# A change to a kernel

A Trainium2 kernel in raw Bass. Each change is traced through the code before it is run; then its result is given, and at the end why.

## The inputs

From the reference program:

~~~python
kernel_name = 'mk_gnn_preln_d2_gnn_r8_59b4fa'
~~~

The reference program's inputs, by name, type and shape:

~~~text
x: float32 [6250, 128]
src: int32 [106250]
dst: int32 [106250]
edge_type_16: int32 [106250]
L0_gnn_W1: float32 [128, 128]
L0_gnn_b1: float32 [128]
L0_gnn_W2: float32 [128, 128]
L0_gnn_b2: float32 [128]
L1_gnn_edge_emb_W: float32 [16, 32]
L1_gnn_msg_W: float32 [128, 160]
L1_gnn_msg_b: float32 [128]
L1_gnn_upd_W: float32 [128, 128]
L1_gnn_upd_b: float32 [128]
L1_gnn_ln_g: float32 [128]
L1_gnn_ln_b: float32 [128]
~~~

## The kernel

This version passes the check below. Parts that the changes do not touch are left out, as marked.

~~~python
import concourse.bass as bass
from concourse import mybir
from contextlib import ExitStack
from collections import namedtuple
P = 128
C = 8
GE = C * P
GROUPS_STEP = 4
STEPS_MAIN = 13
BLOCK_C = GROUPS_STEP * C
GROUPS = 2 * STEPS_MAIN * GROUPS_STEP
Early = namedtuple("Early", "start v blocks groups first")
def gnn_program(nc, N, x, src, dst, first_dst, etype_cols, etype, W1T, b1, W2T, b2, embT, msgWT, msg_b,
                updWT, upd_b, ln_g, ln_b, out):
    fp32 = mybir.dt.float32
    fp16 = mybir.dt.float16
# ... lines 17 to 20 left out
    AX = mybir.AxisListType
    F = x.shape[1]
    TILES = x.shape[0] // P
    SPILL = 3
    BUCKETS = TILES + SPILL
# ... lines 26 to 28 left out
    NB = (B + 4, B + 4, B)
    OFF = (0, NB[0], NB[0] + NB[1])
    SORTED = max(NB)
    EXTRA = SORTED - B
    FIRST = tuple(n * GROUPS_STEP for n in NB)
    NG = tuple(GROUPS - f for f in FIRST)
    GOFF = (0, NG[0], NG[0] + NG[1])
    FIRST_GROUP = B * GROUPS_STEP
    BLOCK_COLS = SORTED * BLOCK_C
    WIN_G, WIN_B = P, 2 * P
    WINDOWS = TILES + 1
    COLS = WINDOWS * P + P
    UNITS = []
    while sum(map(len, UNITS)) < BUCKETS:
        at = sum(map(len, UNITS))
# ... lines 44 to 49 stand in the diff
    SLOTS = 3
    DIGIT = 16
    assert WIN_B == DIGIT * DIGIT
    STEPS = TILES // STEP
# ... lines 54 to 56 left out
    NEAR_SLOTS, RING = 3, 6
    PAIR_UNITS = []
    while sum(map(len, PAIR_UNITS)) < BUCKETS:
        at = sum(map(len, PAIR_UNITS))
        PAIR_UNITS.append(range(at, at + (4 if len(PAIR_UNITS) < 4 else 3)))
    PAIR = 2 * U
    PAIRED = NB[1] // 2 * PAIR
# ... lines 64 to 67 left out
    with ctx:
        def sb(name, shape, dt=fp32):
            return ctx.enter_context(nc.sbuf_tensor(name, shape, dt))
        def sem(name):
            return ctx.enter_context(nc.semaphore(name))
# ... lines 73 to 78 left out
        h2_tab = nc.dram_tensor("h2_tab", (P, TILES, F), fp32, kind="Internal").ap()
        near_tab = nc.dram_tensor("near_tab", (NB[0], P, BUCKETS, WIN_B), bf16, kind="Internal").ap()
        count_tab = nc.dram_tensor("count_tab", (TILES, P), fp32, kind="Internal").ap()
        src_tab = nc.dram_tensor("src_tab", (B, BUCKETS, P), bf16, kind="Internal").ap()
        type_tab = nc.dram_tensor("type_tab", (B, BUCKETS, P), bf16, kind="Internal").ap()
# ... lines 84 to 86 left out
        dst_all = sb("dst_all", [P, GROUPS * C], i32)
        base_all = sb("base_all", [P, GROUPS], i32)
# ... lines 89 to 94 stand in the diff
        slot_dst = sb("slot_dst", [P, B * BUCKETS])
        slot_src2 = [sb(f"slot_src2{k}", [P, BUCKETS, 2], bf16) for k in range(2)]
        slot_dst2 = [sb(f"slot_dst2{k}", [P, BUCKETS, 2], bf16) for k in range(2)]
        rel_pairs = sb("rel_pairs", [P, GROUPS * C - PAIRS_FROM, 2], bf16)
        rel_last = sb("rel_last", [P, EXTRA * BLOCK_C])
        far_block = sb("far_block", [P, EXTRA * BLOCK_C])
        far_group = sb("far_group", [P, EXTRA * BLOCK_C])
# ... lines 102 to 149 left out
        cnt = x_or_cnt[:, :]
# ... lines 151 to 172 left out
            def take(shape, dt=fp32, size=4):
                a, at[0] = carve(region, at[0], shape, dt, size)
                return a
            return take
        region_a = sb("region_a", [P, 6300])
        take = carver(region_a)
        dst_hot = [take([P, J, WIN_B], bf16, 2) for _ in range(2)]
        dst_hot.append(src_in_all[:, :].rearrange("p (j f) -> p j f", f=WIN_B))
        near = [take([P, J, WIN_B], bf16, 2) for _ in range(NEAR_SLOTS)]
        BC = BLOCK_C
# ... lines 183 to 185 left out
        sort_small = take([P, 4, BC])
        split_codes = [take([P, 2 * BC, 2], fp16, 2) for _ in range(2)]
        slot_pairs = take([P, BC, 2], fp16, 2)
        rel_i = take([P, 3, BC], i32)
# ... lines 190 to 192 left out
        take = carver(region_a)
        near_in = [take([P, 2 * len(PAIR_UNITS[0]) * WIN_B], bf16, 2) for _ in range(RING)]
        take = carver(region_a)
        dst_hot_f = [take([P, J, WIN_B]) for _ in range(2)]
        messages = [take([P, J, F]) for _ in range(2)]
        take = carver(region_a)
        hslot = [take([P, n, F]) for _, n in HALVES]
        rslot = [take([P, n, F]) for _, n in HALVES]
        take = carver(region_a)
        wide = HALVES[0][1]
        h_u = [take([P, wide, F]) for _ in range(SLOTS)]
        r_u = [take([P, wide, F]) for _ in range(SLOTS)]
        o_u = [take([P, wide, F]) for _ in range(SLOTS)]
        take = carver(region_a)
        h_t, r_t, o_t = ([take([P, wide, F]) for _ in range(4)] for _ in range(3))
# ... lines 208 to 220 stand in the diff
        h_e = [take([P, wide, F]) for _ in range(2)]
        r_e = h_e
        h2_e = [take([P, wide, F]) for _ in range(2)]
        o_e = [take([P, wide, F]) for _ in range(2)]
        turned = [take([P, wide * P]) for _ in range(2)]
        parts_e = [take([P, wide, K3 * F], bf16, 2) for _ in range(2)]
        btypes_in = [take([P, J * P], bf16, 2) for _ in range(2)]
        take = carver(region_b)
        types_in = [take([P, GE], i32) for _ in range(2)]
        types_hot = [take([P, GE], bf16, 2) for _ in range(2)]
# ... lines 231 to 239 stand in the diff
        bsum_ps = [[banks[:, k, 0:WIN_B] for k in own] for own in ((1, 3), (1, 4), (1, 1))]
        pair_ps = [banks[:, k, 0:2 * WIN_B].rearrange("p (b f) -> p b f", f=WIN_B) for k in (1, 4)]
        spill_ps = [banks[:, k, 0:2 * WIN_B].rearrange("p (b f) -> p b f", f=WIN_B) for k in (5, 6)]
        bcnt_ps = banks[:, 2, 0:WIN_B]
        code_T_ps = banks[0:BUCKETS, 2, 256:512]
        digits_ps = banks[0:DIGIT, 2, 0:DIGIT]
        before_ps = banks[:, 2, 64:64 + TP]
        table_ps = banks[:, 2, 128:128 + 2 * BUCKETS]
# ... lines 248 to 265 left out
        consts = sem("consts")
        cleared = sem("cleared")
        dve_step = sem("dve_step")
# ... lines 269 to 294 left out
        near_stored = sems("near_stored", NEAR_SLOTS)
        near_loaded = sems("near_loaded", RING)
# ... lines 297 to 303 stand in the diff
        block_counted = sem("block_counted")
        coded_ready = sem("coded_ready")
# ... lines 306 to 363 left out
        again_stored = sem("again_stored")
        EDGE_LOADS = 4 * 16
# ... lines 366 to 372 stand in the diff
        FB_ALL = GROUPS * WINDOWS
        FB_ADDS = GROUPS * (3 * WINDOWS + 1)
# ... lines 375 to 383 left out
        class Steps:
            def __init__(self, eng):
                self.eng, self.base, self.n = eng, 0, 0
            def done(self, ins):
                ins.then_inc(dve_step, 1)
                self.n += 1
            def wait(self):
                self.eng.wait_ge(dve_step, self.base + self.n)
# ... lines 392 to 431 left out
        def early_units(layer):
            half = node_of(FIRST[layer])
# ... lines 434 to 510 left out
        def _(sp):
            sp.dma_start(src_all[:, :], src).then_inc(edges_in, 16)
            sp.dma_start(dst_all[:, :], dst).then_inc(edges_in, 16)
            sp.dma_start(base_all[:, :], first_dst.partition_broadcast(P)).then_inc(edges_in, 16)
            sp.dma_start(far[:, 0:BLOCK_COLS].bitcast(i32), etype_cols[:, 0:BLOCK_COLS]).then_inc(edges_in, 16)
# ... lines 516 to 522 left out
            sp.wait_ge(cleared, 4)
# ... lines 524 to 584 left out
            def load_unit(b, u):
                slots = len(UNITS[u]) * P
                for tab_, to in ((src_tab, src_in), (type_tab, btypes_in)):
                    sp.dma_start(to[u % 2][:, 0:slots],
                                 tab_[bass.ds(b, 1), UNITS[u][0]:UNITS[u][-1] + 1, :].rearrange("a t s -> a (t s)")
                                 .broadcast_to([P, slots])).then_inc(src_loaded[u % 2], 16)
# ... lines 591 to 714 left out
        def _(pool):
            def iota(to, pattern, base, mult):
                nc.gpsimd.iota(to, pattern, base=base, channel_multiplier=mult,
                               allow_small_or_imprecise_dtypes=True).then_inc(consts, 1)
# ... lines 719 to 723 left out
            iota(tile_row[:, :], [[1, TP]], 0, 0)
            iota(part_no[:, :], [[0, 1]], 0, 1)
            iota(part_i[:, 0:1], [[0, 1]], 0, 1)
            nc.gpsimd.memset(ones_b[:, :], 1.0).then_inc(consts, 1)
            nc.gpsimd.memset(eps[:, :], EPS).then_inc(consts, 1)
            nc.gpsimd.memset(ones[:, :], 1.0).then_inc(consts, 1)
            nc.gpsimd.memset(below[:, :], 1.0).then_inc(cleared, 1)
# ... lines 731 to 737 stand in the diff
                                    base=0, pattern=[[-1, P]], channel_multiplier=1).then_inc(consts, 1)
            nc.gpsimd.affine_select(out=below[:, :], in_=below[:, :], compare_op=ALU.is_gt, fill=0.0,
                                    base=0, pattern=[[1, P]], channel_multiplier=-1).then_inc(consts, 1)
# ... lines 741 to 744 left out
            def clear_sums(layer):
# ... lines 746 to 753 left out
                nc.gpsimd.memset(agg[:, TILES * P:], 0.0).then_inc(sums_cleared, 1)
# ... lines 755 to 764 left out
            def gather(layer, to, cols, done):
                for c in range(C):
                    nc.gpsimd.indirect_dma_start(
                        out=to[:, c, :], out_offset=None, in_=tab[layer],
                        in_offset=bass.IndirectOffsetOnAxis(ap=cols[:, c:c + 1], axis=0)).then_inc(done, 16)
# ... lines 770 to 785 left out
            for layer in range(LAYERS):
                to = rows_f if layer == 2 else rows
                for k in range(NG[layer]):
# ... lines 789 to 802 left out
                    if this.n == 1:
                        for h in range(2):
                            pool.wait_ge(h_ready[h], 2 * STEPS)
                        nc.gpsimd.memset(cnt, 0.0).then_inc(sums_cleared, 1)
# ... lines 807 to 825 left out
        def _(act):
# ... lines 827 to 837 left out
            def first_parts(i, h, layer, what, value):
                what.then_inc(h_ready[h], 1)
                act.wait_ge(h_ready[h], i * 2 + (layer * 2 * STEPS + 1))
                nc.scalar.activation(htab[:, tiles(i, h), part(0)], value[h], ACT.Copy).then_inc(h_ready[h], 1)
            x_tiles = lambda j, t: xres[:, t, :]
            def make_rows():
                act.wait_ge(code_T_stored, 32 * B)
                for v in range(NV + 1):
# ... lines 846 to 854 left out
                    if v > 0:
                        act.wait_ge(rows_scaled, v)
                        nc.scalar.activation(htab[:, in_unit(v - 1), part(0)], h_u[(v - 1) % SLOTS][:, 0:len(tiles_of(v - 1)), :],
                                             ACT.Copy).then_inc(first_part, 1)
# ... lines 859 to 874 left out
            def source_turned(i):
# ... lines 876 to 880 left out
                nc.scalar.activation(turned[i % 2][:, 0:n], ps[:, 0:n], ACT.Copy).then_inc(turn_read, 1)
            def source_products(i):
# ... lines 883 to 888 left out
                nc.scalar.activation(o_of(i)[:, 0:n, :], ps[:, 0:n, :], ACT.Copy).then_inc(y_read, 1)
# ... lines 890 to 892 left out
            def source_first(i):
# ... lines 894 to 897 left out
                nc.scalar.activation(parts_of(i)[:, :, part(0)], o_of(i)[:, 0:n, :], ACT.Copy).then_inc(first_part, 1)
            def source_second(i):
                n = len(tiles_of(ORDER[1][i]))
                act.wait_ge(rest_made, NV + i + 1)
                nc.scalar.activation(parts_of(i)[:, :, part(1)], r_of(i)[:, 0:n, :], ACT.Copy).then_inc(second_part, 1)
# ... lines 903 to 915 left out
            def sources_again():
                for i, e in enumerate(EARLY[1]):
# ... lines 918 to 925 left out
                    nc.scalar.activation(turned[0][:, 0:n * P], early_turn_ps[:, 0:n * P], ACT.Copy).then_inc(again, 1)
                    act.wait_ge(again, first + 16)
                    nc.scalar.activation(o_e[0][:, 0:n, :], early_y_ps[:, 0:n, :], ACT.Copy).then_inc(again, 1)
                    act.wait_ge(again, first + 17)
                    nc.scalar.activation(parts_e[0][:, 0:n, part(0)], o_e[0][:, 0:n, :], ACT.Copy).then_inc(again, 1)
                    act.wait_ge(again, first + 19)
                    nc.scalar.activation(parts_e[0][:, 0:n, part(1)], r_e[0][:, 0:n, :], ACT.Copy).then_inc(again, 1)
# ... lines 933 to 968 left out
            def tail_last():
                for s in range(NE[2], NV + 1):
                    if s < NV:
# ... lines 972 to 992 stand in the diff
                    act.wait_ge(unit_summed, n - NEAR_SLOTS + 1)
                    act.wait_ge(near_stored[slot], 16 * (n // NEAR_SLOTS))
                for h, (at, most) in enumerate(NEAR_HALVES):
                    own = min(most, m - at)
                    act.wait_ge(near_built, 2 * n + h + 1)
                    nc.scalar.activation(near[slot][:, at:at + own, :], near_ps[h][:, 0:own, :], ACT.Copy)\
                        .then_inc(near_made, 1)
            for layer in range(LAYERS):
                def step(b, first):
                    c = Count(act, layer, b, first)
# ... lines 1003 to 1010 stand in the diff
                            continue
                        early_last(b * U + u)
# ... lines 1013 to 1041 left out
        def _(pe):
# ... lines 1043 to 1054 left out
            def window_count(s):
                for c in range(C):
                    mm(cnt_ps[0], ones_b[:, :], hot_b[s][:, c, :], c == 0, c == C - 1)
# ... lines 1058 to 1061 left out
            def sort_before(n):
                pe.wait_ge(in_tile_ready, n)
# ... lines 1064 to 1071 left out
            def sort_turn(n):
                pe.wait_ge(consts, CONSTS)
# ... lines 1074 to 1085 left out
            def block_count(b):
# ... lines 1087 to 1089 left out
                mm(bcnt_ps, ones[0:DIGIT, :], spread.rearrange("p a b -> p (a b)")).then_inc(block_counted, 1)
            def row_tile(first, t):
                return t if t < TILES else bass.ds(first + (t - TILES), 1)
            def near_build(n, h):
                u, slot = n % U, n % 3
# ... lines 1095 to 1118 left out
            def pick(c, u, j):
                t, slots = UNITS[u][j], slice(j * P, (j + 1) * P)
                left = src_hot[u % 2][:, slots]
# ... lines 1122 to 1159 left out
            pe.wait_ge(consts, CONSTS)
# ... lines 1161 to 1167 left out
            for layer in range(LAYERS):
# ... lines 1169 to 1192 left out
                def loaded_unit(n, firsts):
# ... lines 1194 to 1197 left out
                    to, from_ = pair_ps[pair % 2], near_slot(n)
# ... lines 1199 to 1214 left out
                def step(b, first):
# ... lines 1216 to 1222 left out
                    for u in range(U):
# ... lines 1224 to 1264 left out
                        if layer == 2 and unit_at(k) is not None:
                            i, half = unit_at(k)
# ... lines 1267 to 1290 left out
                with pe.If(far_n > 0):
                    def fb_group(g, first):
# ... lines 1293 to 1295 left out
                        def fb_window(w, first):
                            if layer == 2:
                                pe.wait_ge(fb_msgs, g + 1)
                            else:
# ... lines 1300 to 1306 stand in the diff
                    if layer > 0:
                        for i, e in enumerate(EARLY[layer]):
# ... lines 1309 to 1342 left out
                for v in range(NV):
# ... lines 1344 to 1349 left out
                    if v == 1:
                        pe.wait_ge(count_rows_in, 32)
                        pe.wait_ge(rinv_ready, 1)
                        mm(degree_ps[:, SOON:], count_rows[:, :], ident[0:TILES, SOON:TILES]).then_inc(degree_done, 1)
        @block.vector
        def _(dve):
            steps = Steps(dve)
            V = nc.vector
            def chained(*instructions):
                for make in instructions:
                    steps.done(make())
                    steps.wait()
# ... lines 1362 to 1367 left out
            def mean_and_var():
                steps.wait()
# ... lines 1370 to 1372 left out
                steps.wait()
# ... lines 1374 to 1376 left out
                steps.wait()
                V.scalar_tensor_tensor(out=var[:, :], in0=var[:, :], scalar=1.0 / F, in1=std[:, :],
                                       op0=ALU.mult, op1=ALU.add).then_inc(stats_ready, 1)
            def make_norm(k):
                dve.wait_ge(std_ready, k + 1)
                chained(lambda: V.reciprocal(rstd[k][:, :], std[:, :]))
                V.scalar_tensor_tensor(out=nmr[k][:, :], in0=mean[:, :], scalar=-1.0, in1=rstd[k][:, :],
                                       op0=ALU.mult, op1=ALU.mult).then_inc(norm_ready, 1)
            def rests(i, layer, value, first=False):
                for h in range(2):
# ... lines 1387 to 1389 left out
                    V.tensor_tensor(rslot[h], value[h], htab[:, tiles(i, h), part(0)], ALU.subtract).then_inc(rest_h[h], 1)
# ... lines 1391 to 1406 left out
            int_a, int_b = (spare_rows[:, k * BLOCK_COLS:(k + 1) * BLOCK_COLS].bitcast(i32) for k in range(2))
            float_c = rows[1][:, :, :].rearrange("p c f -> p (c f)").bitcast(fp32)[:, 0:BLOCK_COLS]
            types_i = far[:, 0:BLOCK_COLS].bitcast(i32)
            block_src, block_rel = src_all[:, 0:BLOCK_COLS], rel[:, 0:BLOCK_COLS]
            extra = slice(B * BC, SORTED * BC)
            by_block = lambda a: a.rearrange("p (n c) -> p n c", c=BC)
            first_of_block = lambda a: a[:, FIRST_GROUP:FIRST_GROUP + EXTRA * GROUPS_STEP]\
                .rearrange("p (n g) -> p n g", g=GROUPS_STEP)[:, :, 0:1].broadcast_to([P, EXTRA, BC])
# ... lines 1415 to 1427 stand in the diff
                    chained(lambda: V.tensor_tensor(int_a, int_a, int_b, ALU.add),
                            lambda: V.tensor_copy(codes[:, 0, :], int_a))
                elif k == 2:
                    chained(lambda: V.tensor_tensor(per_group(rel), per_group(dst_all),
                                                    base_all[:, :].unsqueeze(2).broadcast_to([P, GROUPS, C]), ALU.subtract))
                elif k == 3:
                    chained(lambda: V.tensor_single_scalar(float_c, block_rel, 0.0, op=ALU.is_ge),
                            lambda: V.scalar_tensor_tensor(out=float_c, in0=block_rel, scalar=float(WIN_B - 1), in1=float_c,
                                                           op0=ALU.is_le, op1=ALU.mult))
                elif k == 4:
# ... lines 1438 to 1441 left out
                elif k == 5:
                    chained(lambda: V.tensor_tensor(by_block(float_c[:, 0:EXTRA * BC]), by_block(dst_all[:, extra]),
# ... lines 1444 to 1446 left out
                        lambda: V.scalar_tensor_tensor(out=float_c[:, 0:EXTRA * BC], in0=rel_last[:, :], scalar=float(WIN_B - 1),
                                                       in1=float_c[:, 0:EXTRA * BC], op0=ALU.is_le, op1=ALU.mult),
                        lambda: V.scalar_tensor_tensor(out=codes[:, 1, extra], in0=rel_last[:, :], scalar=1.0,
                                                       in1=float_c[:, 0:EXTRA * BC], op0=ALU.add, op1=ALU.mult))
                else:
                    V.tensor_copy(rel_pairs[:, :, :], rel[:, PAIRS_FROM:].unsqueeze(2)
                                  .broadcast_to([P, GROUPS * C - PAIRS_FROM, 2])).then_inc(edges_read, 1)
            twos = lambda a: a.rearrange("p i (k two) -> p i k two", two=2)
            def of_pairs(to, numbers, pairs, op):
                n, size = to.shape[1], to.shape[2]
                return V.tensor_tensor(twos(to), twos(numbers), pairs.unsqueeze(2).broadcast_to([P, n, size // 2, 2]), op)
            by_tile = lambda row: row.unsqueeze(1).broadcast_to([P, T, BC])
            every = lambda row, n: row[:, :].unsqueeze(1).broadcast_to([P, n, row.shape[1]])
            def sort_tiles(b):
# ... lines 1461 to 1502 stand in the diff
                                         .broadcast_to([P, 2 * BC, 2])))
            def make_digit_hot(b):
                if b > 0:
                    dve.wait_ge(digits_done, b)
                steps.wait()
                of_pairs(digit_hot, columns_b[:, 0:DIGIT].unsqueeze(1).broadcast_to([P, 2 * BC, DIGIT]), digit_pairs,
                         ALU.is_equal).then_inc(digit_hot_ready, 1)
            def make_spread(b):
                dve.wait_ge(digits_done, b + 1)
                if b > 0:
                    dve.wait_ge(block_counted, b)
                V.tensor_tensor(spread, digits_ps.unsqueeze(1).broadcast_to([DIGIT, DIGIT, DIGIT]), digit_mask[:, :, :], ALU.mult)\
# ... lines 1515 to 1531 stand in the diff
                    steps.done(V.scalar_tensor_tensor(out=slot_pairs, in0=pair(spill), scalar=float(-P), in1=pair(rank),
                                                      op0=ALU.mult, op1=ALU.add))
                    steps.wait()
                    own = dve.value_load(first_tile[0:1, bass.ds(b * GROUPS_STEP, 1)], min_val=0, max_val=TILES - SPILL)
# ... lines 1536 to 1542 stand in the diff
                for at in range(0, BC, C):
                    last = of_pairs(slot_hot[:, at:at + C, :], every(columns1_h, C), slot_pairs[:, at:at + C, :], ALU.is_equal)
                last.then_inc(coded_ready, 1)
            def sort_slots(b, n):
                dve.wait_ge(table_done, n)
                M = BUCKETS
                if b < B:
                    steps.done(V.tensor_copy(slot_dst[:, b * M:(b + 1) * M], table_ps[:, M:2 * M]))
                steps.done(V.tensor_copy(slot_dst2[b % 2][:, :, :], table_ps[:, M:2 * M].unsqueeze(2).broadcast_to([P, M, 2])))
# ... lines 1552 to 1578 left out
            def make_hots(n):
                b, u = divmod(n, U)
                slot, m = n % 3, len(UNITS[u])
# ... lines 1582 to 1584 left out
                if u == 0:
                    steps.wait()
# ... lines 1587 to 1590 left out
            dve.wait_ge(consts, CONSTS)
# ... lines 1592 to 1599 left out
            own = None
            sort_first(1)
# ... lines 1602 to 1611 stand in the diff
                    sort_ranks(0)
                elif i == 4:
                    own = sort_codes(0, 0)
                if i < STEPS:
                    third_parts(i, 0)
            sort_codes(0, 1, own)
# ... lines 1618 to 1620 left out
            types_of_rows(0)
            types_of_rows(1)
# ... lines 1623 to 1629 stand in the diff
                                       cols.unsqueeze(2).broadcast_to([P, C, P]), ALU.is_equal)
            all_of = lambda row, v: row[:, :].unsqueeze(1).broadcast_to([P, len(tiles_of(v)), F])
            def add_sum(to, ps, t):
                return V.scalar_tensor_tensor(out=to, in0=ps, scalar=rinv[:, t:t + 1], in1=to, op0=ALU.mult, op1=ALU.add)
            def add_b2(v):
                for t in tiles_of(v):
                    last = V.scalar_tensor_tensor(out=xres[:, t, :], in0=b2_all[:, :], scalar=has[:, t:t + 1],
                                                  in1=xres[:, t, :], op0=ALU.mult, op1=ALU.add)
# ... lines 1638 to 1641 left out
            def unit_stats(i):
                v = ORDER[1][i]
                dve.wait_ge(products_done, NV + i + 1)
                steps.wait()
# ... lines 1646 to 1666 left out
            def unit_moments(layer, i):
                own = in_unit(ORDER[layer][i])
                steps.wait()
                steps.done(spread_of(own))
                steps.wait()
                steps.done(squares_of(own))
                steps.wait()
# ... lines 1674 to 1720 left out
            def rows_again():
                for i, e in enumerate(EARLY[1]):
# ... lines 1723 to 1749 left out
                    V.tensor_tensor(r_e[0][:, 0:n, :], o_e[0][:, 0:n, :], parts_e[0][:, 0:n, part(0)], ALU.subtract).then_inc(again, 1)
# ... lines 1751 to 1767 left out
            def last_scaled(i):
# ... lines 1769 to 1771 left out
                V.tensor_tensor(z_e[i % 3][:, 0:n, :], z_e[i % 3][:, 0:n, :], all_of(g_all, v), ALU.mult).then_inc(z_scaled, 1)
# ... lines 1773 to 1785 left out
            def last_again():
                for i, e in enumerate(EARLY[2]):
# ... lines 1788 to 1811 left out
                    V.tensor_tensor(z[:, 0:n, :], z[:, 0:n, :], all_of(g_all, e.v), ALU.mult).then_inc(again, 1)
# ... lines 1813 to 1815 left out
            def far_edges(piece):
# ... lines 1817 to 1820 left out
                if piece == 0:
                    steps.wait()
# ... lines 1823 to 1826 left out
                    steps.wait()
# ... lines 1828 to 1846 left out
                elif piece == 3:
                    own, beyond = mask[:, 0:EXTRA * BC], spare[:, 0:EXTRA * BC]
# ... lines 1849 to 1867 left out
                else:
                    dve.wait_ge(limits_made, 1)
                    base, low, high = (mask[:, k * GROUPS:(k + 1) * GROUPS] for k in range(3))
# ... lines 1871 to 1877 left out
                    V.tensor_single_scalar(far_one[:, :], far_max[:, 0:1], 0.0, op=ALU.is_ge).then_inc(far_ready, 1)
            now = (NB[0] - B) * BC
            far_n = None
            for layer in range(LAYERS):
                def window_add(at, size, ps, cps, groups, blocks, added, counted, spill=None):
                    base = dve.value_load(base_all[0:1, bass.ds(at, 1)], min_val=0, max_val=N)
# ... lines 1884 to 1891 left out
                    if layer == 0:
# ... lines 1893 to 1896 left out
                        V.tensor_tensor(cnt[:, window], cnt[:, window], cps, ALU.add).then_inc(counted, 1)
                def group_add(k, blocks):
                    this = Group(layer, k)
                    dve.wait_ge(summed[this.ring], this.done)
                    slot = this.slot if layer else 0
                    window_add(this.g, WIN_G, sum_ps[slot], cnt_ps[slot], this.n, blocks, group_added, group_counted)
                    if layer == 2 and unit_at(k) is not None:
                        i, half = unit_at(k)
# ... lines 1905 to 1909 left out
                def block_add(b, groups):
# ... lines 1911 to 1917 left out
                    spill = spill_ps[b // 2 % 2][:, b % 2, :] if layer == 1 and b * U < PAIRED else None
# ... lines 1919 to 1922 left out
                def main(b, first):
# ... lines 1924 to 1961 left out
                    def sort_step(u):
                        if u == 0:
                            if b == 0:
                                sort_own()
                                sort_ranks(1)
                            if b + 1 < SORTED:
                                owns.append(sort_codes(b + 1, 0))
                            make_digit_hot(b)
                        elif u == 1:
                            if b < B:
                                sort_turned(b, b + 1, 32 * b if b else None)
                            if b + 1 < SORTED:
                                sort_codes(b + 1, 1, owns[-1])
                            if b + 2 < SORTED:
                                sort_tiles(b + 2)
                        elif u == 2 and b + 1 < SORTED:
                            sort_hot()
                        elif u == 3 and b + 1 < NB[0]:
                            digits_of(b + 1)
                        elif u == 5:
                            if b + 1 < SORTED:
                                dve.wait_ge(table_done, b + 2)
                            if b + 2 < SORTED:
                                sort_first(b + 3)
                            make_spread(b)
# ... lines 1987 to 1995 stand in the diff
                        if b == NB[0] - 1 and u >= 3:
                            far_edges(u - 3)
# ... lines 1998 to 2035 left out
                owns = []
# ... lines 2037 to 2045 left out
                if layer == 0:
                    dve.wait_ge(far_known, 1)
# ... lines 2048 to 2053 stand in the diff
                    def fb_group(g, first):
                        V.tensor_copy(fb_idx_cols[:, :], src_all[:, bass.ds(g * C, C)]).then_inc(fb_idx, 1)
                        if layer == 2:
                            dve.wait_ge(fb_types_in, g * 16 + 16)
                            make_types_hot(0).then_inc(fb_types_hot, 1)
                        dve.wait_ge(fb_gathered, g * (16 * C) + 16 * C * (layer * GROUPS + 1))
# ... lines 2060 to 2071 stand in the diff
                            V.tensor_tensor(agg[:, window], agg[:, window], sum_ps[0], ALU.add).then_inc(fb_added, 1)
                            if layer == 0:
                                V.tensor_tensor(cnt[:, window], cnt[:, window], cnt_ps[0], ALU.add).then_inc(fb_added, 1)
# ... lines 2075 to 2092 left out
                def unit_rest(v):
# ... lines 2094 to 2097 left out
                    V.tensor_tensor(r_u[v % SLOTS][:, 0:n, :], h_u[v % SLOTS][:, 0:n, :], htab[:, in_unit(v), part(0)],
                                    ALU.subtract).then_inc(rest_made, 1)
                def unit_third(v):
                    dve.wait_ge(second_part, v + 1)
                    V.tensor_tensor(htab[:, in_unit(v), part(2)], r_u[v % SLOTS][:, 0:len(tiles_of(v)), :],
                                    htab[:, in_unit(v), part(1)], ALU.subtract).then_inc(parts_ready[UNITS_POST[v][1]], 1)
# ... lines 2104 to 2141 left out
def kernel(**inputs):
# ... lines 2143 to 2147 left out
    N, F = a["x"].shape
# ... lines 2149 to 2180 left out
~~~

## The check

Each version is built for the chip and then run in the instruction-level simulator with its race detector on. The run must end, and the outputs must be finite and agree with the reference within bounds. A version can fail by a data race, a semaphore race, a deadlock, NaN or inf, wrong values, a read of memory that it has not written, or a refusal by the build. The simulator fills memory that was never written with NaN and refuses most reads of bytes that still belong to an earlier tile.

## Change 1, to the kernel above

~~~diff
--- before.py
+++ after.py
@@ -44,6 +44,7 @@
         UNITS.append(range(at, at + (7 if len(UNITS) < 4 else 6)))
     U, J = len(UNITS), 7
     assert sum(map(len, UNITS)) == BUCKETS and U % 2 == 0
+    assert BLOCK_C == 32 and TILES == 49
     assert N + WIN_G <= COLS and N - 1 + WIN_B <= COLS
     HALVES = ((0, 4), (4, 3))
     STEP = 7
@@ -89,6 +90,7 @@
         rel = sb("rel", [P, GROUPS * C])
         far = sb("far", [P, GROUPS * C])
         tile_no = sb("tile_no", [P, BLOCK_COLS, 2], fp16)
+        tile_flat = sb("tile_flat", [P, BLOCK_COLS], fp16)
         codes = sb("codes", [P, 2, BLOCK_COLS], fp16)
         first_tile = sb("first_tile", [P, GROUPS], i32)
         rank1 = sb("rank1", [P, BLOCK_COLS])
@@ -208,13 +210,14 @@
         region_b = sb("region_b", [P, 6528])
         take = carver(region_b)
         BC, T = BLOCK_C, TILES
-        BC1 = BC + 2
-        SCAN_TILES = 13
-        tile_ext, ranks_ext = (take([P, T, BC1], fp16, 2) for _ in range(2))
-        scan_mask = take([P, SCAN_TILES, BC1], fp16, 2)
         TP = T + T % 2
+        earlier = take([P, BC, TP], fp16, 2)
+        same = take([P, BC, BC], fp16, 2)
+        up_to = take([P, BC, BC], fp16, 2)
+        before_row = take([P, TP], fp16, 2)
         tile_by_col = take([P, BC, TP], fp16, 2)
-        in_tile, in_ranks = tile_ext[:, :, 2:], ranks_ext[:, :, 2:]
+        tile_row = take([P, TP], fp16, 2)
+        digit_mask = take([DIGIT, DIGIT, DIGIT], bf16, 2)
         coded = take([P, BC, 2 * BUCKETS], fp16, 2)
         slot_hot = take([P, BC, P], fp16, 2)
         take = carver(region_b)
@@ -231,9 +234,7 @@
         btypes_hot = [take([P, J * P], bf16, 2) for _ in range(2)]
         z_e = [take([P, wide, F]) for _ in range(3)]
         limits = sb("limits", [P, 2, GROUPS])
-        SCANS = [slice(t, min(t + SCAN_TILES, T)) for t in range(0, T, SCAN_TILES)]
-        tile_row = sb("tile_row", [P, TP], fp16)
-        digit_mask = sb("digit_mask", [DIGIT, DIGIT, DIGIT], bf16)
+        all_w = limits[:, 0, 0:C]
         banks = ctx.enter_context(nc.psum_tensor("banks", [P, 8, 512], fp32))
         sum_ps = [banks[:, 0, 2 * s * P:(2 * s + 1) * P] for s in range(2)]
         cnt_ps = [banks[:, 0, (2 * s + 1) * P:(2 * s + 2) * P] for s in range(2)]
@@ -297,7 +298,7 @@
         messages_ready = sem("messages_ready")
         in_tile_ready = sem("in_tile_ready")
         before_done = sem("before_done")
-        in_row_ready = sem("in_row_ready")
+        counts_cleared = sem("counts_cleared")
         digit_hot_ready = sem("digit_hot_ready")
         digits_done = sem("digits_done")
         spread_ready = sem("spread_ready")
@@ -366,7 +367,7 @@
         WEIGHT_LOADS = (11 + P // TYPES) * 16
         UNITS_POST = [(i, h) for i in range(STEPS) for h in range(2)]
         NV = len(UNITS_POST)
-        CONSTS = 14
+        CONSTS = 15
         SOON = STEP
         MARGIN = 40
         APART = 7
@@ -731,7 +732,10 @@
             nc.gpsimd.memset(ident[:, :], 0.0).then_inc(cleared, 1)
             nc.gpsimd.memset(b1_row[:, :], 0.0).then_inc(cleared, 1)
             nc.gpsimd.memset(digit_mask[:, :, :], 0.0).then_inc(cleared, 1)
-            pool.wait_ge(cleared, 4)
+            nc.gpsimd.memset(up_to, 1.0).then_inc(cleared, 1)
+            pool.wait_ge(cleared, 5)
+            nc.gpsimd.affine_select(out=up_to, in_=up_to, compare_op=ALU.is_ge, fill=0.0,
+                                    base=0, pattern=[[1, BC], [-1, BC]], channel_multiplier=0).then_inc(consts, 1)
             nc.gpsimd.affine_select(out=digit_mask[:, :, :], in_=digit_mask[:, :, :], compare_op=ALU.not_equal, fill=1.0,
                                     base=0, pattern=[[-1, DIGIT], [0, DIGIT]], channel_multiplier=1).then_inc(consts, 1)
             nc.gpsimd.affine_select(out=ident[:, :], in_=ident[:, :], compare_op=ALU.not_equal, fill=1.0,
@@ -972,21 +976,13 @@
                         standard_deviation(2, s)
                     if s > NE[2]:
                         last_rows(s - 1)
-            def tile_rows(n, pieces):
-                act.wait_ge(in_tile_ready, n)
-                for k in pieces:
-                    own = SCANS[k]
-                    nc.scalar.activation(in_tile[:, own, :], tile_by_col[:, :, own].rearrange("p c t -> p t c"), ACT.Copy)\
-                        .then_inc(in_row_ready, 1)
             act.wait_ge(consts, CONSTS)
-            tile_rows(1, range(4))
             make_std(1)
             for i in range(STEPS):
                 for h in range(2):
                     if i > 0:
                         act.wait_ge(rest_h[h], i)
                     first_parts(i, h, 0, normalise(i, h, hslot, ACT.Relu, x_tiles, 0), hslot)
-            tile_rows(2, range(4))
             def near_of(n):
                 slot, m = n % NEAR_SLOTS, len(UNITS[n % U])
                 if n >= NEAR_SLOTS:
@@ -1003,8 +999,6 @@
                     for u in range(U):
                         if layer == 0:
                             near_of(b * U + u)
-                            if u in (2, 3) and b + 2 < SORTED:
-                                tile_rows(b + 3, (2 * u - 4, 2 * u - 3))
                             continue
                         if layer == 1:
                             early_sources(b * U + u)
@@ -1300,7 +1294,7 @@
                                 pe.wait_ge(fb_gathered, g * (16 * C) + 16 * C * (layer * GROUPS + 1))
                             pe.wait_ge(fb_hot, g * WINDOWS + w + (layer * FB_ALL + 1))
                             if layer == 0:
-                                window_count(0)
+                                window_count(1)
                             window_sum(layer, 0).then_inc(fb_summed, 1)
                         loop(pe, WINDOWS, fb_window)
                     loop(pe, GROUPS, fb_group)
@@ -1415,13 +1409,12 @@
             block_src, block_rel = src_all[:, 0:BLOCK_COLS], rel[:, 0:BLOCK_COLS]
             def edge_tiles():
                 dve.wait_ge(edges_in, EDGE_LOADS)
-                steps.done(V.memset(scan_mask, 1.0))
-                steps.done(V.memset(tile_ext[:, :, 0:2], 0.0))
                 chained(lambda: V.tensor_single_scalar(int_a, block_src, 7, op=ALU.arith_shift_right),
                         lambda: V.tensor_copy(tile_no[:, :, :], int_a.unsqueeze(2).broadcast_to([P, BLOCK_COLS, 2])))
-                steps.done(V.memset(scan_mask[:, :, 0:1], 0.0))
+                steps.done(V.tensor_copy(tile_flat[:, :], int_a))
             def edge_codes(k):
                 if k == 0:
+                    steps.wait()
                     chained(lambda: V.tensor_single_scalar(int_a, block_src, P - 1, op=ALU.bitwise_and))
                     chained(lambda: V.tensor_single_scalar(int_b, types_i, 7, op=ALU.logical_shift_left))
                 elif k == 1:
@@ -1461,42 +1454,28 @@
                 of_pairs(tile_by_col, every(tile_row, BC), tile_no[:, b * BC:(b + 1) * BC, :], ALU.is_equal).then_inc(in_tile_ready, 1)
             def sort_first(n):
                 dve.wait_ge(before_done, n)
-                steps.done(V.tensor_copy(tile_ext[:, :, 1], before_ps[:, 0:T]))
-            def sort_scan(n, pieces):
-                if pieces[0] == 0:
-                    steps.wait()
-                flat = lambda a: a.rearrange("p t c -> p (t c)")
-                for k in pieces:
-                    own = SCANS[k]
-                    dve.wait_ge(in_row_ready, 4 * n + k - 3)
-                    steps.done(V.tensor_tensor_scan(flat(ranks_ext[:, own, :]), flat(scan_mask[:, 0:own.stop - own.start, :]), flat(tile_ext[:, own, :]),
-                                                    0.0, ALU.mult, ALU.add))
+                steps.done(V.tensor_copy(before_row, before_ps))
+            def sort_same(b, piece):
+                cols = slice(b * BC, (b + 1) * BC)
+                if piece == 0:
+                    steps.done(of_pairs(same, every(tile_flat[:, cols], BC), tile_no[:, cols, :], ALU.is_equal))
+                    return
+                steps.wait()
+                steps.done(V.tensor_tensor(same, same, up_to, ALU.mult))
             def sort_own():
                 steps.wait()
-                steps.done(V.tensor_tensor(in_ranks, in_ranks, in_tile, ALU.mult))
+                steps.done(V.tensor_tensor(earlier, tile_by_col, before_row.unsqueeze(1).broadcast_to([P, BC, TP]), ALU.mult))
+                steps.done(V.tensor_tensor(same[:, :, 0:16], same[:, :, 0:16], same[:, :, 16:32], ALU.add))
             def sort_ranks(b):
-                left = T
-                while left > 13:
-                    half = left // 2
+                for to, from_, at, n in ((earlier, earlier, 26, 24), (earlier, same, 0, 16), (earlier, earlier, 14, 12)):
                     steps.wait()
-                    steps.done(V.tensor_tensor(in_ranks[:, 0:half, :], in_ranks[:, 0:half, :], in_ranks[:, left - half:left, :], ALU.add))
-                    left -= half
+                    steps.done(V.tensor_tensor(to[:, :, 0:n], to[:, :, 0:n], from_[:, :, at:at + n], ALU.add))
                 steps.wait()
-                chained(lambda: V.tensor_reduce(out=rank1[:, b * BC:(b + 1) * BC],
-                                                in_=in_ranks[:, 0:left, :].rearrange("p t c -> p c t"), axis=AX.X, op=ALU.add))
+                chained(lambda: V.tensor_reduce(out=rank1[:, b * BC:(b + 1) * BC], in_=earlier[:, :, 0:14], axis=AX.X, op=ALU.add))
             def digits_of(b):
-                near, placed, spill, above = (sort_small[:, i, :] for i in range(4))
                 here = rel_last[:, (b - B) * BC:(b - B + 1) * BC] if b >= B else rel[:, b * BC:(b + 1) * BC]
-                first = first_tile[:, b * GROUPS_STEP:b * GROUPS_STEP + 1]
-                chained(lambda: V.tensor_tensor(above, tile_no[:, b * BC:(b + 1) * BC, 0], first.broadcast_to([P, BC]),
-                                                ALU.subtract),
-                        lambda: V.scalar_tensor_tensor(out=placed, in0=above, scalar=0.0, in1=spill, op0=ALU.is_ge, op1=ALU.mult),
-                        lambda: V.scalar_tensor_tensor(out=placed, in0=above, scalar=float(SPILL - 1), in1=placed,
-                                                       op0=ALU.is_le, op1=ALU.mult),
-                        lambda: V.tensor_tensor(placed, placed, near, ALU.add),
-                        lambda: V.scalar_tensor_tensor(out=above, in0=here, scalar=1.0, in1=placed, op0=ALU.add, op1=ALU.mult),
-                        lambda: V.tensor_single_scalar(rel_i[:, 0, :], above, -1.0, op=ALU.add),
-                        lambda: V.tensor_single_scalar(rel_i[:, 1, :], rel_i[:, 0, :], 4, op=ALU.arith_shift_right))
+                chained(lambda: V.tensor_copy(rel_i[:, 0, :], here))
+                steps.done(V.tensor_single_scalar(rel_i[:, 1, :], rel_i[:, 0, :], 4, op=ALU.arith_shift_right))
                 steps.done(V.tensor_single_scalar(rel_i[:, 2, :], rel_i[:, 0, :], DIGIT - 1, op=ALU.bitwise_and))
                 steps.wait()
                 steps.done(V.tensor_copy(digit_pairs, rel_i[:, 1:3, :].rearrange("p k c -> p (k c)").unsqueeze(2)
@@ -1515,17 +1494,16 @@
                     .then_inc(spread_ready, 1)
             def sort_codes(b, k, own=None):
                 rank = rank1[:, bass.ds(b * BC, BC)]
-                near, beyond, spill, slot = (sort_small[:, i, :] for i in range(4))
+                near, spill = (sort_small[:, i, :] for i in (0, 2))
                 pair = lambda a: a.unsqueeze(2).broadcast_to([P, BC, 2])
                 by_code = lambda a: a.rearrange("p (k c) two -> p k c two", k=2)
                 block_codes = codes[:, :, b * BC:(b + 1) * BC].unsqueeze(3).broadcast_to([P, 2, BC, 2])
                 two = lambda a: pair(a).unsqueeze(1).broadcast_to([P, 2, BC, 2])
                 if k == 0:
                     steps.done(V.tensor_single_scalar(near, rank, float(P), op=ALU.is_le))
-                    steps.done(V.tensor_single_scalar(beyond, rank, float(P), op=ALU.is_gt))
                     steps.wait()
-                    steps.done(V.scalar_tensor_tensor(out=spill, in0=rank, scalar=float(2 * P), in1=beyond,
-                                                      op0=ALU.is_le, op1=ALU.mult))
+                    steps.done(V.scalar_tensor_tensor(out=spill, in0=rank, scalar=float(2 * P), in1=near,
+                                                      op0=ALU.is_le, op1=ALU.subtract))
                     steps.done(V.tensor_tensor(by_code(split_codes[0]), block_codes, two(near), ALU.mult))
                     steps.wait()
                     steps.done(V.tensor_tensor(by_code(split_codes[1]), block_codes, two(spill), ALU.mult))
@@ -1536,7 +1514,7 @@
                 cols = slice(k * BC, (k + 1) * BC)
                 at = k * BUCKETS
                 chained(lambda: of_pairs(coded[:, :, at:at + TP], tile_by_col, split_codes[0][:, cols, :], ALU.mult))
-                steps.done(V.tensor_tensor(coded[:, :, at + T:at + BUCKETS], in_tile[:, bass.ds(own, SPILL), :].rearrange("p t c -> p c t"),
+                steps.done(V.tensor_tensor(coded[:, :, at + T:at + BUCKETS], tile_by_col[:, :, bass.ds(own, SPILL)],
                                            split_codes[1][:, cols, 0:1].broadcast_to([P, BC, SPILL]), ALU.mult))
                 return own
             def sort_hot():
@@ -1602,10 +1580,8 @@
             for i in range(STEPS + 1):
                 if i < STEPS:
                     rests(i, 0, hslot, i == 0)
-                if i == 0:
-                    sort_scan(1, (0, 1))
-                elif i == 1:
-                    sort_scan(1, (2, 3))
+                if i < 2:
+                    sort_same(0, i)
                 elif i == 2:
                     sort_own()
                 elif i == 3:
@@ -1623,7 +1599,8 @@
             sort_first(2)
             sort_slots(0, 1)
             make_hots(0)
-            sort_scan(2, (0, 1, 2, 3))
+            sort_same(1, 0)
+            sort_same(1, 1)
             def make_hot(layer, s, cols):
                 to = hot[s][:, :, :] if layer == 2 else hot_b[s]
                 return V.tensor_tensor(to, (columns if layer == 2 else columns_b)[:, :].unsqueeze(1).broadcast_to([P, C, P]),
@@ -1987,9 +1964,9 @@
                             if b + 1 < SORTED:
                                 sort_slots(b + 1, b + 2)
                             if b + 2 < SORTED:
-                                sort_scan(b + 3, (0, 1))
+                                sort_same(b + 2, 0)
                         elif u == 6 and b + 2 < SORTED:
-                            sort_scan(b + 3, (2, 3))
+                            sort_same(b + 2, 1)
                             sort_own()
                         elif u == 7 and b + 2 < SORTED:
                             sort_ranks(b + 2)
@@ -2048,6 +2025,9 @@
                     far_n = dve.value_load(flag[0:1, 0:1], min_val=0, max_val=P)
                 with dve.If(far_n > 0):
                     ADDS = 3 * WINDOWS + 1
+                    if layer == 0:
+                        V.memset(cnt, 0.0).then_inc(counts_cleared, 1)
+                        dve.wait_ge(counts_cleared, 1)
                     if layer == 2:
                         V.tensor_copy(far[:, extra], far_group[:, :]).then_inc(far_swapped, 1)
                         dve.wait_ge(far_swapped, 1)
@@ -2060,12 +2040,18 @@
                         if layer == 2:
                             dve.wait_ge(fb_types_done, g + 1)
                             V.tensor_tensor(rows_f[0], type_ps, rows_f[0], ALU.add).then_inc(fb_pre, 1)
+                        if layer == 0:
+                            V.tensor_copy(all_w, dst_all[:, bass.ds(g * C, C)])
                         V.tensor_copy(far_w[:, :], far[:, bass.ds(g * C, C)]).then_inc(fb_added, 1)
                         def fb_window(w, first):
                             at = g * WINDOWS + w + (layer * FB_ALL + 1)
                             dve.wait_ge(fb_added, g * ADDS + w * 3 + (layer * ADDS * GROUPS + 1))
+                            if layer == 0:
+                                make_hot(layer, 1, all_w)
                             make_hot(layer, 0, far_w[:, :]).then_inc(fb_hot, 1)
                             dve.wait_ge(fb_hot, at)
+                            if layer == 0:
+                                V.tensor_single_scalar(all_w, all_w, float(-P), op=ALU.add)
                             V.tensor_single_scalar(far_w[:, :], far_w[:, :], float(-P), op=ALU.add).then_inc(fb_added, 1)
                             dve.wait_ge(fb_summed, at)
                             window = bass.ds(w * P, P)
~~~

### Trace

1. Hunks in order.
- Assert `BLOCK_C == 32 and TILES == 49`.
- New SBUF `tile_flat`.
- Region_b recarved: `earlier`, `same`, `up_to`, `before_row`, `tile_row`, `digit_mask` in; `tile_ext`, `ranks_ext`, `scan_mask` out.
- `SCANS` and two separate tensors dropped; `all_w` aliases `limits`.
- `in_row_ready` becomes `counts_cleared`; `CONSTS` 14 to 15.
- Pool: `up_to` memset and select, wait 5 on `cleared`.
- ACT: `tile_rows` and its three call sites removed.
- PE: fallback uses `window_count(1)`.
- DVE: `edge_tiles`, `sort_first`, `sort_same`, `sort_own`, `sort_ranks`, `digits_of` and `sort_codes` rewritten; startup and `sort_step` calls changed.
- Fallback, layer 0: clear `cnt`, copy `all_w`, build `hot_b[1]`.

2. Region_b size, with TP = 50 and BUCKETS = 52. In bytes: `earlier` 32·50·2 = 3200, `same` 2048, `up_to` 2048, `before_row` 100, `tile_by_col` 3200, `tile_row` 100, `digit_mask` 16·16·2 = 512, `coded` 32·104·2 = 6656, `slot_hot` 32·128·2 = 8192. The sum is 26056; the region holds 6528·4 = 26112. It fits, and every piece is a multiple of 4 bytes. Outside it, `tile_flat` adds 64 bytes per block; the SBUF total cannot be formed, and two small tensors went away.

3. Does `take([DIGIT, DIGIT, DIGIT])` give 16 partitions? The body of `carve` is left out. `make_spread` combines `digit_mask[:, :, :]` with a broadcast `[DIGIT, DIGIT, DIGIT]`, so a 128-partition result would not match. `spread` itself is used bare, in the style of carved pieces, and feeds a matmul against `ones[0:DIGIT, :]`. That suggests 16-partition carving, but the line is unseen.

4. Is region_b overwritten while the moved constants live? `digit_mask` lies at bytes 10696 to 11208 and is last read by `make_spread(NB[0]-1)` at u = 5. That is one block later than the sort buffers, so the lifetime grew. The second carve, taking F = 128 and `wide` = 4, puts `o_e[1]` at 10240 to 12288 and `btypes_in` at 22528 to 26112. The `btypes_in` load that SP could prefetch misses `digit_mask` and overlaps only `slot_hot`, as the old layout did. `o_e` is written by ACT from products of layer-1 results, which need later DVE adds in layer 1. `up_to` and `tile_row` end with the sort. The waits at the first writes are partly left out, but nothing printed puts an overlapping write before that read.

5. Pool. Memsets of `below`, `ident`, `b1_row`, `digit_mask` and now `up_to` give `cleared` = 5; Pool waits 5 before any select. SP still has `sp.wait_ge(cleared, 4)`. Can `up_to` stand in for one of the first four? All five increments come from Pool, whose queue the Trainium skill states to be strict FIFO, and an instruction completes only when all eight cores report. Value 4 is therefore `digit_mask`, as before. The select keeps 1 where i − k ≥ 0, so k ≤ i. One `consts` increment is added and `CONSTS` is 15.

6. `tile_flat`: written by `steps.done(V.tensor_copy(tile_flat[:, :], int_a))` after the chained copy to `tile_no`. `sort_same(0, 0)` reads it with no `steps.wait()`. Is that a same-engine hazard? `sort_tiles(0)` needs `tile_no`, so it follows `edge_tiles`, and its `in_tile_ready` increment is on a later DVE instruction. PE waits for it, and `sort_first(1)` waits `before_done`. That wait precedes the read, so the copy has finished. `edge_codes(0)` overwrites `int_a` only after its new `steps.wait()`.

7. Rank values. `same[i,k]` is tile[k] == tile[i]; times `up_to`, it counts k ≤ i. `earlier[i,t]` selects `before_row[t]` at the edge's own tile. `before_row` copies all 50 columns of `before_ps`, declared with TP columns; tile 49 matches no edge. The matmul filling column 49 is left out, but the operand `tile_by_col` has 50 columns.
Folds: `same` 0:16 += 16:32. Then `earlier` 0:24 += 26:50, leaving 0:26; 0:16 += `same` 0:16; 0:12 += 14:26, leaving 0:14. The reduction over 0:14 counts every term once, the same inclusive rank the scan gave.

8. Waits in that chain. `sort_same(.,1)` waits before the multiply, `sort_own` waits before both of its instructions, and `sort_ranks` waits before each fold. Startup: i = 0, 1 `sort_same(0,·)`, 2 own, 3 ranks, 4 codes. Block 0 at u = 0 takes block 1 ranks, with `same` filled by `sort_same(1,·)`. Middle b: u = 5 `sort_first(b+3)` and `sort_same(b+2,0)`, u = 6 multiply and own, u = 7 ranks. The last trip stops at b + 2 = SORTED − 1. One block's `same` is consumed before the next is made.

9. `tile_by_col` now feeds the spill part too: `tile_by_col[:, :, bass.ds(own, SPILL)]`, with `own` ≤ 46, stays inside 49. At u = 1 `sort_codes(b+1, 1)` comes before `sort_tiles(b+2)`, so the right block is present. PE's read is closed by the earlier `sort_first` wait. The ACT reader is gone, so no wait is missing for it.

10. `spill` = (rank ≤ 256) − (rank ≤ 128), which is 1 exactly for 129 to 256, the old product. `near` is complete after `steps.wait()`.

11. `digits_of` no longer drops unplaced edges. A negative or ≥ 256 `rel` shifts to a digit outside 0..15 and matches nothing. Unplaced edges inside the window are now counted; does the degree become wrong? Only if far edges exist, and then layer 0 clears `cnt` and recounts all of `dst_all`. Without far edges, every edge is placed. The conversion and shift keep an int32 chain with waits.

12. Fallback. `all_w` is copied before `far_w`, whose `fb_added` increment is waited on before `make_hot(layer, 1, all_w)`. DVE's FIFO puts the unsignalled copy first. The second `make_hot` carries `fb_hot` after both, so PE's `window_count(1)` sees both. The decrement of `all_w` comes after `fb_hot`, and the next window's threshold, 3 higher, includes the following `far_w` increment. `fb_summed` protects `hot_b[1]` from rewriting. `limits` was read in `far_edges`, earlier on DVE. `cnt` clear is waited through `counts_cleared`.

13. Weighing: no step leads to a failure. The riskiest new access is `sort_same(0, 0)` reading `tile_flat`, closed by `dve.wait_ge(before_done, n)`. Residual risk sits in the unseen carving of 16 partitions and the region_b reuse. The forecast is that the version passes.

Verdict before the run: it passes the check (chance of passing: 81 in 100).

### Result

The version failed with a data race.

~~~text
RaceCondition: Single-core race (core 0)
WRITE(region_b) without proper synchronization with prior op READ(region_b) which is DVE instruction #123, but this WRITE is only synchronized with DVE instructions through #122.
Prior Instruction I-26061 : DVE TensorTensor wait:S[dve_step]>=55 out=[dt.float16@region_b_set+5705:[[13056, 128], [104, 32], [1, 3]]] in=[dt.float16@region_b_set:R[DVE_tmp_26033][[13056, 128], [50, 32], [1, 3]], dt.float16@region_a_set+10184:[[12600, 128], [2, 32], [0, 3]]] op=AluOpType.mult  update:S[dve_step]++1
Current Instruction I-26066 : DVE TensorTensor out=[dt.float16@region_b_set+3698:[[13056, 128], [1, 1600]]] in=[dt.float16@region_b_set+5298:[[13056, 128], [0, 32], [1, 50]], dt.float16@tile_no_set+64:[[1088, 128], [2, 32], [0, 25], [1, 2]]] op=AluOpType.is_equal  update:S[in_tile_ready]++1
~~~

## Trying a fix

The write is `sort_tiles(1)`: region_b_set+3698 is `tile_by_col` (1600 + 1024 + 1024 + 50 fp16 elements precede it), and tile_no_set+64 is block 1. The read, DVE #123 (I-26061), is the spill product of `sort_codes(0, 1, own)`: its output at 5705 is `coded` at 5604 plus 52 + 49. Change 1 made that product read `tile_by_col[:, :, bass.ds(own, SPILL)]` instead of `in_tile`. Its `steps.done` has no wait behind it. Only #122, the last chained product, has been waited for when `tile_by_col` is rewritten. Step 9 of the trace checked PE and ACT but not this DVE reader. At u == 1, `sort_codes(b + 1, 1, owns[-1])` before `sort_tiles(b + 2)` has the same slip. A repair must complete the read before the write; `steps.wait()` inside `sort_tiles` mends both places.

~~~diff
--- before.py
+++ after.py
@@ -1452,4 +1452,5 @@
             every = lambda row, n: row[:, :].unsqueeze(1).broadcast_to([P, n, row.shape[1]])
             def sort_tiles(b):
+                steps.wait()
                 of_pairs(tile_by_col, every(tile_row, BC), tile_no[:, b * BC:(b + 1) * BC, :], ALU.is_equal).then_inc(in_tile_ready, 1)
             def sort_first(n):
~~~

The spill product increments `dve_step`, and the new wait asks for every step counted so far, so #123 is finished before `tile_by_col` is written, at startup and at u == 1. The wait counts only increments of instructions already issued on DVE, so it adds no deadlock, count or space. What remains is a second fault behind the first: region_b reuse across left-out lines, or the fallback's clear of `cnt`. The other printed sort buffers have waits between their uses. Chance of passing: 83 in 100.

The patched version passed the check.

The pass confirms that ordering the spill read before the rewrite closes the reported race, and no second fault showed; the patched version was not run on a chip. It cures the fault by the checker's rule: the spill product is now complete before the next `sort_tiles` writes, at startup and at u == 1. No run tested the loop's call alone. Taking #122 for the last chained product likely holds, but the printed lines do not number it.

## Why change 1 failed

The rule that decides the case comes from the message: on DVE, a same-engine overwrite needs a wait or an explicit drain that covers the earlier read. Before the change the spill read used `in_tile`, and the `tile_by_col` read in `sort_codes` was the chained product, whose own wait covered it. The Trainium skill calls VectorE's queue strict FIFO and reports stale data for a same-engine read after a write without a semaphore. The race here is a write after a read, and whether it does harm on a chip is not shown by these runs.

The trace in hindsight. Step 9 went wrong. It saw that "`sort_codes(b+1, 1)` comes before `sort_tiles(b+2)`" and used that issue order only to show that the right block is present. It never asked whether the new read has finished by the next write.

The printed code showed the gap: the first product is in `chained(...)`, which waits, the second is in a bare `steps.done(...)` before `return own`, and `sort_tiles` opens with `of_pairs(tile_by_col, ...` without a `steps.wait()`.

Step 8 went through the waits of `same` and `earlier` only, so it did not catch this either. Step 13 was wrong to conclude that no step leads to a failure. It named the `tile_flat` read as the riskiest access, where `before_done` does close it. The sizes in step 2 hold.

To carry over. When a read is moved from a copy to the buffer the copy came from, check the next writer of that buffer, on the same engine too, for a wait that covers the new read. A wait covering an earlier read of that buffer does not by itself cover the new one.
